# A change to a kernel

A Trainium2 kernel in raw Bass for eight cores. Each change is traced through the code before it is run; then its result is given, and at the end why.

## The inputs

From the reference program:

~~~python
kernel_name = 'mk_seq_postln_d1_jaxref_1024_b21275'
def setup_inputs(seed: int = 0):
    np.random.seed(seed)
    _w = jnp.asarray
    def _L0_attn_setup():
        import jax, jax.numpy as jnp
        import numpy as np
        B, S, D, K = (4, 4096, 1024, 64)
        key = jax.random.key(seed)
        kx, kq, kk, kv, ko = jax.random.split(key, 5)
        scale = 1.0 / np.sqrt(D)
        return {'x': jax.random.normal(kx, (B, S, D), dtype=jnp.float32), 'Wq': jax.random.uniform(kq, (K, D), dtype=jnp.float32, minval=-scale, maxval=scale), 'Wk': jax.random.uniform(kk, (K, D), dtype=jnp.float32, minval=-scale, maxval=scale), 'Wv': jax.random.uniform(kv, (K, D), dtype=jnp.float32, minval=-scale, maxval=scale), 'Wo': jax.random.uniform(ko, (D, K), dtype=jnp.float32, minval=-1.0 / np.sqrt(K), maxval=1.0 / np.sqrt(K))}
    _L0_attn_in = _L0_attn_setup()
    def _L0_ffn_setup():
        import jax, jax.numpy as jnp
        import numpy as np
        B, S, H, E, K, F = (4, 2048, 1024, 8, 512, 4096)
        key = jax.random.key(seed)
        k0, k1, k2, k3 = jax.random.split(key, 4)
        sc = lambda d: 1.0 / np.sqrt(d).astype(np.float32)
        return {'x': jax.random.normal(k0, (B, S, H), jnp.float32), 'Wg': jax.random.normal(k1, (E, H), jnp.float32) * sc(H), 'W1': jax.random.normal(k2, (E, H, F), jnp.float32) * sc(H), 'b1': jnp.zeros((E, F), jnp.float32), 'W2': jax.random.normal(k3, (E, F, H), jnp.float32) * sc(F), 'b2': jnp.zeros((E, H), jnp.float32)}
    _L0_ffn_in = _L0_ffn_setup()
    _d = {
        "L0_attn_x": _L0_attn_in["x"],
        "L0_attn_Wq": _L0_attn_in["Wq"],
        "L0_attn_Wk": _L0_attn_in["Wk"],
        "L0_attn_Wv": _L0_attn_in["Wv"],
        "L0_attn_Wo": _L0_attn_in["Wo"],
        "L0_ffn_Wg": _L0_ffn_in["Wg"],
        "L0_ffn_W1": _L0_ffn_in["W1"],
        "L0_ffn_b1": _L0_ffn_in["b1"],
        "L0_ffn_W2": _L0_ffn_in["W2"],
        "L0_ffn_b2": _L0_ffn_in["b2"],
    }
    _x0 = _d["L0_attn_x"]
    _d["L0_attn_x"] = jax.random.normal(jax.random.fold_in(jax.random.key(seed), 1), (8, 2048, 1024), dtype=_x0.dtype)
    del _x0
    return _d
~~~

## The kernel

This version passes the check below. Parts that the changes do not touch are left out, as marked.

~~~python
import numpy as np
import ml_dtypes
import concourse.bass as bass
import concourse.mybir as mybir
from concourse.bass_utils import run_bass_kernel_spmd
from contextlib import ExitStack
F32 = mybir.dt.float32
BF16 = mybir.dt.bfloat16
I32 = mybir.dt.int32
AF = mybir.ActivationFunctionType
ALU = mybir.AluOpType
IOA = bass.IndirectOffsetOnAxis
AX = mybir.AxisListType.X
S = 2048
D = 1024
HT = 8
E = 8
F = 4096
FT = 32
QD = 64
KSEL = 512
NCH = S // 128
NG = 4
NS = KSEL // 128
EPS = 1e-5
ROUNDS = 10
RING = 14
NPC = 16
T_FFN = FT + 2 * (3 + NS)
V_FFN = 2 * NS
S_ORDER = [[0, 1, 2, 3], [2, 3, 0, 1]]
AM_OFF = [0, 512, 896, 1152]
EARLY = 6
def piece_done(gi):
    e, k = divmod(gi, NPC)
    if k < 8:
        return e * T_FFN + 4 * (k + 1)
    hh, q = divmod(k - 8, 4)
    base = e * T_FFN + FT + hh * (3 + NS)
    return base + (q + 1 if q < 3 else 3 + NS)
def out_done(e, hh, i):
    return e * T_FFN + FT + hh * (3 + NS) + 3 + i + 1
def build_program():
    nc = bass.Bass("TRN2", target_bir_lowering=False)
    def din(name, shape, dt=F32):
        return nc.dram_tensor(name, shape, dt, kind="ExternalInput").ap()
# ... lines 47 to 55 left out
    b2_d = din("b2", [E, D])
# ... lines 57 to 59 left out
    out_d = nc.dram_tensor("out", [S, D], F32, kind="ExternalOutput").ap()
    x1acc = nc.dram_tensor("x1acc", [S, D], F32, kind="Internal").ap()
    x1bf = nc.dram_tensor("x1bf", [S, D], BF16, kind="Internal").ap()
    with ExitStack() as st_:
        def sb(name, shape, dt=F32):
            return st_.enter_context(nc.sbuf_tensor(name, shape, dt))
        def sem(name):
            return st_.enter_context(nc.semaphore(name))
        big0 = sb("big0", [128, FT * 512], BF16)
        ring = sb("ring", [128, RING, 4096], BF16)
        exT2 = [sb(f"exT{i}", [128, HT * KSEL], BF16) for i in range(2)]
        exg = sb("exg", [128, NS, D], BF16)
        outsb = sb("outsb", [128, NS, D], F32)
        pick_a = sb("pick_a", [128, NCH, 128], BF16)
        def h1T(k_):
            return big0[:, k_ * KSEL:(k_ + 1) * KSEL]
        slot = [ring[:, i, :].rearrange("p (j f) -> p j f", j=HT) for i in range(RING)]
        xTf = [big0[:, 8192 * i:8192 * (i + 1)].bitcast(F32).rearrange(
            "p (k t) -> p k t", k=HT) for i in range(2)]
        xTb = [exT2[i][:].rearrange("p (k t) -> p k t", k=HT) for i in range(2)]
        def two_slots(i):
            return ring[:, i:i + 2, :].rearrange("p s f -> p (s f)").bitcast(F32)
        xn = [outsb[:]] + [two_slots(i).rearrange("p (c d) -> p c d", d=D)
                           for i in (8, 10, 12)]
        x2 = ring[:, 2:10, :].rearrange("p s f -> p (s f)").bitcast(F32).rearrange(
            "p (c d) -> p c d", d=D)
        xsel = [t.bitcast(F32).rearrange("p (c d) -> p c d", d=D)
                for t in (exg[:].rearrange("p s d -> p (s d)"), exT2[0][:])]
        pre_f = two_slots(6)
        wkvq_f = pre_f[:, 0:1536]
        woT_f = pre_f[0:QD, 1536:2560]
        woN_f = pre_f[:, 2560:3072].rearrange("p (k m) -> p k m", k=HT)
        part = [pre_f[:, 3072 + 128 * i:3200 + 128 * i] for i in range(2)]
        pre_b = exg[:].rearrange("p s d -> p (s d)")
# ... lines 94 to 117 left out
        ones_b = sb("ones_b", [1, 128], BF16)
# ... lines 119 to 150 left out
        slot_a = sb("slot_a", [128, NCH, E], BF16)
        slot_b = sb("slot_b", [128, NCH, E], BF16)
        pick_b = sb("pick_b", [128, NCH, NS], BF16)
        pay = sb("pay", [128, NCH, NS, 5], BF16)
        dg = sb("dg", [128, NS, 5])
        gsum = sb("gsum", [128, NS])
        G2 = [sb(f"G{i}", [128, NS]) for i in range(2)]
        idx2 = [sb(f"idx{i}", [128, NS], I32) for i in range(2)]
        b1f = sb("b1f", [128, E, FT])
        b2bf2 = [sb(f"b2bf{i}", [1, D], BF16) for i in range(2)]
        cb = sb("cb_s", [128, 1060], BF16)
        cf = sb("cf_s", [128, 128])
        cns = sb("cns", [128, 2])
        step_s = sb("step_s", [128, ROUNDS, 8], I32)
        identb = cb[:, 0:128]
        cmask = cb[:, 128:640]
        same = cb[:, 640:768]
        before = cb[:, 768:896]
        ids_sb = cb[:, 896:928].rearrange("p (c t) -> p c t", t=2)
        iota_s = cb[:, 928:1060]
        identf = cf[:]
        C_EPS = cns[:, 0:1]
        C_NEG = cns[0:QD, 1:2]
# ... lines 174 to 184 left out
        bank = [st_.enter_context(nc.psum_tensor(f"bank{i}", [128, 512], F32))
# ... lines 186 to 197 left out
        PS4 = [bank[2], bank[3], bank[0], bank[1]]
# ... lines 199 to 205 left out
        s_xn = [sem(f"s_xn{g}") for g in range(NG)]
# ... lines 207 to 219 left out
        s_q = sem("s_q")
        s_gx = sem("s_gx")
# ... lines 222 to 235 left out
        s_lgx = sem("s_lgx")
        s_del = sem("s_del")
        s_x1p = sem("s_x1p")
        s_sq = sem("s_sq")
        s_var = sem("s_var")
        s_ln = sem("s_ln")
        s_rstd = sem("s_rstd")
        s_nmr = sem("s_nmr")
        s_lgm = sem("s_lgm")
        s_esm = sem("s_esm")
        s_sm = sem("s_sm")
        s_norm = sem("s_norm")
        s_x1b = sem("s_x1b")
        s_x1st = sem("s_x1st")
        s_probT = sem("s_probT")
        s_cnt = sem("s_cnt")
        s_sum = sem("s_sum")
        s_tot = sem("s_tot")
        s_base = sem("s_base")
        s_slot = sem("s_slot")
        s_slotT = sem("s_slotT")
        s_pick = sem("s_pick")
        s_disp = sem("s_disp")
        s_idx = sem("s_idx")
        s_gat = sem("s_gat")
        s_ext = sem("s_ext")
        s_exe = sem("s_exe")
        s_wld = [sem(f"s_wld{i}") for i in range(RING)]
        s_b2p = [sem("s_b2a"), sem("s_b2b")]
        s_tffn = sem("s_tffn")
        s_vffn = sem("s_vffn")
        s_affn = sem("s_affn")
        s_gsc = sem("s_gsc")
        s_x2ld = [sem(f"s_x2ld{i}") for i in range(NCH)]
        s_var2 = sem("s_var2")
        s_ln2 = sem("s_ln2")
        s_rstd2 = sem("s_rstd2")
        s_shift2 = sem("s_shift2")
        s_norm2 = sem("s_norm2")
        s_ost = sem("s_ost")
        s_xsel = sem("s_xsel")
        s_fvar = sem("s_fvar")
        s_fln = sem("s_fln")
# ... lines 279 to 283 left out
        block = st_.enter_context(nc.Block())
        @block.sync
        def _(sync):
            def load_xT(g):
                if g >= 2:
                    sync.wait_ge(s_gx, g - 1)
                sync.dma_start(out=xTf[g % 2].rearrange("p k t -> p (k t)"),
                               in_=xT_d[g]).then_inc(s_xT[g], 16)
            def load_xn(g):
                sync.dma_start(
                    out=xn[g],
                    in_=x_d[512 * g:512 * (g + 1), :].rearrange("(c p) d -> p c d", p=128),
                ).then_inc(s_xn[g], 16)
            sync.dma_start(out=wg_f.rearrange("p k e -> p (k e)"),
                           in_=wg_d).then_inc(s_wg, 16)
            sync.dma_start(out=wkvq_f, in_=wkvq_d).then_inc(s_wkvq, 16)
            for h, s_half in ((0, s_xT[0]), (1, s_xTh)):
                sync.dma_start(
                    out=xTf[0][:, 4 * h:4 * h + 4, :].rearrange("p k t -> p (k t)"),
                    in_=xT_d[0, :, 2048 * h:2048 * (h + 1)]).then_inc(s_half, 16)
            sync.dma_start(out=cb[:], in_=cb_d).then_inc(s_cst, 16)
            sync.dma_start(out=woN_f.rearrange("p k m -> p (k m)"),
                           in_=woN_d).then_inc(s_woN, 16)
            load_xT(1)
            sync.dma_start(out=woT_f, in_=woT_d).then_inc(s_woT, 16)
            sync.dma_start(out=cf[:], in_=cf_d).then_inc(s_cst, 16)
            load_xn(0)
            load_xT(2)
            load_xn(1)
            load_xT(3)
            load_xn(2)
            load_xn(3)
            for g in range(NG):
                sync.wait_ge(s_norm, 4 * (g + 1))
                sync.dma_start(
                    out=x1acc[512 * g:512 * (g + 1), :].rearrange("(c p) d -> p c d", p=128),
                    in_=xn[g]).then_inc(s_x1st, 16)
            sync.wait_ge(s_gsc, 16 * NS * (E - 1))
            for c in range(NCH):
                if c % 2 == 0:
                    sync.wait_ge(s_tffn, piece_done((E - 1) * NPC + 2 + c // 2))
                sync.dma_start(out=x2[:, c, :],
                               in_=x1acc[128 * c:128 * (c + 1), :]).then_inc(s_x2ld[c], 16)
            for c in range(NCH):
                sync.wait_ge(s_norm2, c + 1)
                sync.dma_start(out=out_d[128 * c:128 * (c + 1), :],
                               in_=x2[:, c, :]).then_inc(s_ost, 16)
            sync.wait_ge(s_ost, 16 * NCH)
        @block.gpsimd
        def _(gpsimd):
            def wload(gi):
                e, k = divmod(gi, NPC)
                if gi >= RING:
                    gpsimd.wait_ge(s_tffn, piece_done(gi - RING))
                src = w1_d[e, k] if k < 8 else w2_d[e, (k - 8) // 4, (k - 8) % 4]
                gpsimd.dma_start(out=ring[:, gi % RING, :],
                                 in_=src).then_inc(s_wld[gi % RING], 16)
            def gathers(e):
                gpsimd.wait_ge(s_idx, e + 1)
                if e > 0:
                    gpsimd.wait_ge(s_ext, NS * e)
                for sN in range(NS):
                    gpsimd.indirect_dma_start(
                        exg[:, sN, :], None,
                        x1bf, IOA(idx2[e % 2][:, sN:sN + 1], 0),
                    ).then_inc(s_gat, 16)
            def b2load(e):
                if e >= 2:
                    gpsimd.wait_ge(s_tffn, out_done(e - 2, 1, NS - 1))
                gpsimd.dma_start(out=b2bf2[e % 2][:],
                                 in_=b2_d[e:e + 1, :]).then_inc(s_b2p[e % 2], 16)
            def scatter_adds(e):
                if e > 0:
                    gpsimd.wait_ge(s_gsc, 16 * NS * e)
                gpsimd.wait_ge(s_vffn, e * V_FFN + V_FFN)
                for sN in range(NS):
                    gpsimd.indirect_dma_start(
                        x1acc, IOA(idx2[e % 2][:, sN:sN + 1], 0),
                        outsb[:, sN, :], None,
                        compute_op=ALU.add,
                    ).then_inc(s_gsc, 16)
            gpsimd.wait_ge(s_woT, 16)
            gpsimd.tensor_copy(woT_b, woT_f).then_inc(s_woTb, 1)
            b2load(0)
            b2load(1)
            def cast_hi(g):
                gpsimd.wait_ge(s_xT[g], 16)
                gpsimd.wait_ge(s_xTc, g)
                if g >= 2:
                    gpsimd.wait_ge(s_q, g - 1)
                gpsimd.tensor_copy(xTb[g % 2][:, 4:8, :],
                                   xTf[g % 2][:, 4:8, :]).then_inc(s_xTc, 1)
            def norm(g):
                gpsimd.wait_ge(s_nmr, g + 1)
                for c in range(4 * g, 4 * g + 4):
                    gpsimd.tensor_scalar(xn[g][:, c % 4, :], xn[g][:, c % 4, :],
                                         rstd1[:, c:c + 1], nmr1[:, c:c + 1],
                                         ALU.mult, ALU.add).then_inc(s_norm, 1)
                gpsimd.wait_ge(s_norm, 4 * (g + 1))
                gpsimd.dma_start(
                    out=x1bf[512 * g:512 * (g + 1), :].rearrange("(c p) d -> p c d", p=128),
                    in_=xn[g]).then_inc(s_x1b, 16)
            cast_hi(1)
            cast_hi(2)
            norm(0)
            cast_hi(3)
            norm(1)
            gpsimd.wait_ge(s_xn[3], 16)
            wload(0)
            wload(1)
            norm(2)
            wload(2)
            wload(3)
            norm(3)
            wload(4)
            wload(5)
            gpsimd.wait_ge(s_x1b, 16 * NG)
            gathers(0)
            wload(6)
            wload(7)
            gpsimd.wait_ge(s_x1st, 16 * NG)
            for gi in range(8, RING):
                wload(gi)
            for gi in range(RING, E * NPC):
                e, k = divmod(gi - RING, NPC)
                wload(gi)
                if k == 0 and e > 0:
                    scatter_adds(e - 1)
                if k == 3 and e + 1 < E:
                    gathers(e + 1)
                if k == 12 and e + 2 < E:
                    b2load(e + 2)
            gpsimd.wait_ge(s_ext, NS * E)
            gpsimd.wait_ge(s_gsc, 16 * NS * (E - 1))
            for sN in range(NS):
                gpsimd.indirect_dma_start(
                    xsel[sN // 2][:, sN % 2, :], None,
                    x1acc, IOA(idx2[(E - 1) % 2][:, sN:sN + 1], 0),
                ).then_inc(s_xsel, 16)
            gpsimd.wait_ge(s_ost, 16 * NCH)
            for i in range(NS):
                sN = S_ORDER[1][i]
                gpsimd.wait_ge(s_fnorm, i + 1)
                gpsimd.indirect_dma_start(
                    out_d, IOA(idx2[(E - 1) % 2][:, sN:sN + 1], 0),
                    outsb[:, sN, :], None,
                ).then_inc(s_fout, 16)
            gpsimd.wait_ge(s_fout, 16 * NS)
        @block.tensor
        def _(tensor):
            def mm_kv(g, lo, hi):
                for kt in range(lo, hi):
                    mm = tensor.matmul(bank[0][:], wkvq_b[:, kt, 0:128], xTb[g % 2][:, kt, :],
                                       start=False, stop=(kt == HT - 1))
                return mm
            def mm_q(g, lo, hi):
                for kt in range(lo, hi):
                    mm = tensor.matmul(bank[1][0:QD, :], wkvq_b[:, kt, 128:192],
                                       xTb[g % 2][:, kt, :],
                                       start=False, stop=(kt == HT - 1))
                return mm
            def bias_kv():
                tensor.matmul(bank[0][:], kbias[:], one_row[:], start=True, stop=False)
            def bias_q():
                tensor.matmul(bank[1][0:QD, :], ones_b[0:1, 0:QD], one_row[:],
                              start=True, stop=False)
            def t_kv(g):
                tensor.wait_ge(s_feat, 2 * g - 1)
                tensor.wait_ge(s_vb, g)
                if g >= 2:
                    tensor.wait_ge(s_x1p, 4 * (g - 2) + 1)
                bias_kv()
                tensor.wait_ge(s_xTb, g + 1)
                mm_kv(g, 0, 4)
                tensor.wait_ge(s_xTc, g + 1)
                mm_kv(g, 4, HT).then_inc(s_kv, 1)
            def t_q(g):
                tensor.wait_ge(s_feat, 2 * g)
                bias_q()
                mm_q(g, 0, HT).then_inc(s_q, 1)
            def t_gate(g):
                if g > 0:
                    tensor.wait_ge(s_part, g)
                    tensor.wait_ge(s_amb, 4 * g)
                for kt in range(HT):
                    for c in range(4):
                        mm = tensor.matmul(gx_ps[32 * c:32 * (c + 1), :], wg_c[:, kt, :],
                                           xTf[g % 2][:, kt, 128 * c:128 * (c + 1)],
                                           start=(kt == 0), stop=(kt == HT - 1))
                mm.then_inc(s_gx, 1)
            def t_am(g):
                tensor.wait_ge(s_feat, 2 * g + 2)
# ... lines 476 to 479 left out
                for c in range(4):
                    mm = tensor.transpose(kvt_ps[:, 128 * c:128 * (c + 1)],
                                          KVb[:, 128 * c:128 * (c + 1)], identb)
                mm.then_inc(s_kvt, 1)
                for j in range(4):
                    mm = tensor.matmul(am_ps[j], KVb[0:QD, 128 * j:128 * (j + 1)],
                                       Qb[g % 2][:, 128 * j:512],
                                       start=True, stop=True)
                mm.then_inc(s_am, 1)
            def t_num(g):
                if g > 0:
# ... lines 491 to 496 left out
                for j in range(4):
                    n = 128 * (4 - j)
                    mm = tensor.matmul(bank[5][0:QD + 1, 128 * j:512], kvt[:, j, 64:129],
                                       amb[:, AM_OFF[j]:AM_OFF[j] + n],
                                       start=(g == 0 and j == 0), stop=(j == 3))
                mm.then_inc(s_num, 1)
                for c in range(4):
                    mm = tensor.matmul(st_ps, kvt[:, c, 0:QD],
                                       kvt[:, c, 64:129], start=(c == 0), stop=(c == 3))
                mm.then_inc(s_st, 1)
            def t_gd(g):
                if g + 1 < NG:
                    tensor.wait_ge(s_feat, 2 * g + 4)
                tensor.wait_ge(s_part, g + 1)
                tensor.transpose(xt_ps, part[g % 2], identf)
                tensor.wait_ge(s_numf, g + 1)
                for c in range(4):
                    mm = tensor.matmul(gd_ps[:, c, :], num_f[:, 128 * c:128 * (c + 1)], gw_e[:],
                                       start=True, stop=True)
                mm.then_inc(s_gd, 1)
            def t_delta(g, c, b):
                tensor.matmul(bank[b][:], num_b[:, 128 * c:128 * (c + 1)],
                              woT_b[:, 0:512], start=True, stop=True)
                tensor.matmul(bank[b + 1][:], num_b[:, 128 * c:128 * (c + 1)],
                              woT_b[:, 512:1024], start=True, stop=True).then_inc(s_del, 1)
            tensor.wait_ge(s_init, 1)
            tensor.wait_ge(s_wgs, 1)
            tensor.matmul(wm_ps, mean_w, wg_s[:], start=True, stop=True).then_inc(s_wgm, 1)
            tensor.wait_ge(s_wb, 1)
            bias_kv()
# ... lines 527 to 531 left out
            mm_kv(0, 4, HT).then_inc(s_kv, 1)
            mm_q(0, 4, HT).then_inc(s_q, 1)
            tensor.wait_ge(s_wgc, 1)
            t_gate(0)
            tensor.wait_ge(s_woN, 16)
            for kt in range(HT):
                mm = tensor.matmul(gw_ps, woN_f[:, kt, :], wg_c[:, kt, 0:E],
                                   start=(kt == 0), stop=(kt == HT - 1))
            mm.then_inc(s_gw, 1)
            tensor.wait_ge(s_cst, 32)
            t_am(0)
# ... lines 543 to 572 left out
            for r in range(ROUNDS):
                tensor.wait_ge(s_cnt, r + 1)
                tensor.matmul(bank[3][:, 0:8], same, cnt[:],
                              start=True, stop=True).then_inc(s_sum, 1)
            tensor.wait_ge(s_tot, 1)
            tensor.matmul(bank[3][:, 0:2], before, tot[:], start=True, stop=True)
            tensor.matmul(bank[3][:, 2:4], same, tot[:],
                          start=True, stop=True).then_inc(s_base, 1)
            tensor.wait_ge(s_slot, 1)
            tensor.transpose(bank[2][:, 0:128], slot_t, identf).then_inc(s_slotT, 1)
            def t_dispatch(e):
                tensor.wait_ge(s_pick, e + 1)
                for c in range(NCH):
                    mm = tensor.matmul(ps_gd, pick_a[:, c, :],
                                       pay[:, c, :, :].rearrange("p s v -> p (s v)"),
                                       start=(c == 0), stop=(c == NCH - 1))
                mm.then_inc(s_disp, 1)
            def t_exT(e, sN):
                if sN == 0:
                    tensor.wait_ge(s_gat, 16 * NS * (e + 1))
                if NS * e + sN >= 2:
                    tensor.wait_ge(s_exe, NS * e + sN - 1)
                for kt in range(HT):
                    mm = tensor.transpose(ps_ex[sN % 2][:, 128 * kt:128 * (kt + 1)],
                                          exg[:, sN, 128 * kt:128 * (kt + 1)], identb)
                mm.then_inc(s_ext, 1)
            t_dispatch(0)
            for sN in range(NS):
                t_exT(0, sN)
            for e in range(E):
                AB = e * FT
                VB = e * V_FFN
                tensor.wait_ge(s_exe, NS * (e + 1))
                for g8 in range(8):
                    if g8 == 2 and e + 1 < E:
                        t_dispatch(e + 1)
                    gi = e * NPC + g8
                    tensor.wait_ge(s_wld[gi % RING], 16 * (gi // RING + 1))
                    for jj in range(4):
                        kk = g8 * 4 + jj
                        if AB + kk - 1 > 0:
                            tensor.wait_ge(s_affn, AB + kk - 1)
                        if kk < 2 and e > 0:
                            tensor.wait_ge(s_vffn, VB - 4 + kk + 1)
                        for kt in range(HT):
                            mm = tensor.matmul(bank[kk % 2][:],
                                               slot[gi % RING][:, kt, 128 * jj:128 * (jj + 1)],
                                               exT2[e % 2][:, kt * KSEL:(kt + 1) * KSEL],
                                               start=(kt == 0), stop=(kt == HT - 1))
                        mm.then_inc(s_tffn, 1)
                tensor.wait_ge(s_b2p[e % 2], 16 * (e // 2 + 1))
                if e > 0:
                    tensor.wait_ge(s_vffn, VB)
                for hh in range(2):
                    for q in range(4):
                        gi = e * NPC + 8 + 4 * hh + q
                        tensor.wait_ge(s_wld[gi % RING], 16 * (gi // RING + 1))
                        if hh == 0:
                            tensor.wait_ge(s_affn, AB + 8 * (q + 1))
                        for i in range(NS):
                            sN = S_ORDER[hh][i] if q == 3 else i
                            if hh == 0 and q == 0 and sN == 2:
                                tensor.wait_ge(s_affn, AB + FT)
                            if hh == 1 and q == 0:
                                tensor.wait_ge(s_vffn, VB + sN + 1)
                            for f in range(8):
                                mm = tensor.matmul(PS4[sN][:],
                                                   h1T(8 * q + f)[:, 128 * sN:128 * (sN + 1)],
                                                   slot[gi % RING][:, f, :],
                                                   start=(q == 0 and f == 0), stop=False)
                            if q == 3:
                                mm = tensor.matmul(PS4[sN][:], ones_b[:],
                                                   b2bf2[e % 2][0:1, 512 * hh:512 * (hh + 1)],
                                                   start=False, stop=True)
                                mm.then_inc(s_tffn, 1)
                        if q < 3:
                            mm.then_inc(s_tffn, 1)
                        if hh == 1 and e + 1 < E:
                            t_exT(e + 1, q)
        @block.vector
        def _(vector):
            vcnt = [0]
            def vg(ins):
                ins.then_inc(s_vself, 1)
                vcnt[0] += 1
                vector.wait_ge(s_vself, vcnt[0])
            def cast_lo(g):
                vector.wait_ge(s_xT[g], 16)
                if g >= 2:
                    vector.wait_ge(s_q, g - 1)
                vector.tensor_copy(xTb[g % 2][:, 0:4, :],
                                   xTf[g % 2][:, 0:4, :]).then_inc(s_xTb, 1)
            def feats(g):
                vector.wait_ge(s_exp, 2 * g + 1)
                if g > 0:
                    vector.wait_ge(s_am, g)
                vector.scalar_tensor_tensor(KVb[0:QD, :], exp_k, 1.0, bank[0][0:QD, :],
                                            ALU.min, ALU.max).then_inc(s_feat, 1)
                vector.wait_ge(s_exp, 2 * g + 2)
                vector.scalar_tensor_tensor(Qb[g % 2], exp_q, 1.0, bank[1][0:QD, :],
                                            ALU.min, ALU.max).then_inc(s_feat, 1)
            def stats_a(g):
                cs = slice(4 * g, 4 * g + 4)
                vg(vector.tensor_tensor(mean1[:, cs], sums[:, cs, 0], sums[:, cs, 1], ALU.add))
                vg(vector.tensor_scalar_mul(mean1[:, cs], mean1[:, cs], 1.0 / D))
                vg(vector.tensor_tensor(msq1[:, cs], mean1[:, cs], mean1[:, cs], ALU.mult))
                vector.wait_ge(s_sq, 4 * g + 4)
                vector.scalar_tensor_tensor(var1[:, cs], ssq[:, cs], 1.0 / D, msq1[:, cs],
                                            ALU.mult, ALU.subtract).then_inc(s_var, 1)
            def stats_b(g):
                cs = slice(4 * g, 4 * g + 4)
                vector.wait_ge(s_rstd, g + 1)
                vector.scalar_tensor_tensor(nmr1[:, cs], mean1[:, cs], -1.0, rstd1[:, cs],
                                            ALU.mult, ALU.mult).then_inc(s_nmr, 1)
                vg(vector.tensor_tensor(
                    lg[:, cs, :], lgx[:, cs, :],
# ... lines 689 to 694 left out
            def stats_c(g):
                cs = slice(4 * g, 4 * g + 4)
                vector.wait_ge(s_esm, g + 1)
                vg(vector.reduce_sum(esum[:, cs].unsqueeze(2), e_sb[:, cs, :], AX))
                vg(vector.reciprocal(erec[:, cs], esum[:, cs]))
                vector.tensor_tensor(
                    sm_sb[:, cs, :], e_sb[:, cs, :],
                    erec[:, cs].unsqueeze(2).broadcast_to((128, 4, E)),
                    ALU.mult).then_inc(s_sm, 1)
            vector.memset(one_row[:], 1.0)
            vector.memset(ones_b[:], 1.0)
# ... lines 706 to 717 left out
            def masks(g):
                vector.wait_ge(s_am, g + 1)
                for j in range(4):
                    n = 128 * (4 - j)
                    vector.tensor_tensor(amb[:, AM_OFF[j]:AM_OFF[j] + n],
                                         am_ps[j], cmask[:, 0:n],
                                         ALU.mult).then_inc(s_amb, 1)
            def x_plus_attn(g, c, b):
                cc = 4 * g + c
                vector.wait_ge(s_del, cc + 1)
                vector.scalar_tensor_tensor(
                    xn[g][:, c, 0:512], bank[b][:], rden[:, cc:cc + 1],
                    xn[g][:, c, 0:512], ALU.mult, ALU.add,
                    accum_out=sums[:, cc, 0:1])
                vector.scalar_tensor_tensor(
                    xn[g][:, c, 512:1024], bank[b + 1][:], rden[:, cc:cc + 1],
                    xn[g][:, c, 512:1024], ALU.mult, ALU.add,
                    accum_out=sums[:, cc, 1:2]).then_inc(s_x1p, 1)
# ... lines 736 to 754 left out
            for g in range(NG):
# ... lines 756 to 774 left out
                vector.tensor_tensor(lgx[:, cs, :], gdr[:, cs, :], xg_ps,
                                     ALU.add).then_inc(s_lgx, 1)
                if g + 2 < NG:
                    cast_lo(g + 2)
                vector.wait_ge(s_xn[g], 16)
                x_plus_attn(g, 0, 0)
                x_plus_attn(g, 1, 5)
# ... lines 782 to 830 left out
            vector.scalar_tensor_tensor(slot_t, gt, 4096.0, eq,
                                        ALU.add, ALU.add).then_inc(s_slot, 1)
            vg(vector.tensor_copy(gsplit[:, :, :, 1], gres))
            vg(vector.tensor_tensor(gsplit[:, :, :, 2], gres, gsplit[:, :, :, 1],
# ... lines 835 to 843 left out
            def picks(e):
                if e > 0:
                    vector.wait_ge(s_disp, e)
                vector.tensor_tensor(
                    pick_a[:],
                    slot_a[:, :, e].unsqueeze(2).broadcast_to((128, NCH, 128)),
                    iota_s[:, 0:128].unsqueeze(1).broadcast_to((128, NCH, 128)),
                    ALU.is_equal)
                vg(vector.tensor_tensor(
                    pick_b[:],
                    slot_b[:, :, e].unsqueeze(2).broadcast_to((128, NCH, NS)),
                    iota_s[:, 128:128 + NS].unsqueeze(1).broadcast_to((128, NCH, NS)),
                    ALU.is_equal))
                vector.tensor_tensor(
                    pay[:, :, :, 0:2],
                    pick_b[:].unsqueeze(3).broadcast_to((128, NCH, NS, 2)),
                    ids_sb.unsqueeze(2).broadcast_to((128, NCH, NS, 2)),
                    ALU.mult)
                vector.tensor_tensor(
                    pay[:, :, :, 2:5],
                    pick_b[:].unsqueeze(3).broadcast_to((128, NCH, NS, 3)),
                    gsplit[:, :, e, :].unsqueeze(2).broadcast_to((128, NCH, NS, 3)),
                    ALU.mult).then_inc(s_pick, 1)
            def slots_of(e):
                if e >= 2:
                    vector.wait_ge(s_gsc, 16 * NS * (e - 1))
                vector.wait_ge(s_disp, e + 1)
                vg(vector.tensor_copy(dg[:].rearrange("p s v -> p (s v)"), ps_gd))
                vector.scalar_tensor_tensor(idx2[e % 2][:], dg[:, :, 1], 128.0,
                                            dg[:, :, 0], ALU.mult,
                                            ALU.add).then_inc(s_idx, 1)
                vg(vector.tensor_tensor(gsum[:], dg[:, :, 2], dg[:, :, 3], ALU.add))
                vg(vector.tensor_tensor(G2[e % 2][:], gsum[:], dg[:, :, 4], ALU.add))
            picks(0)
            slots_of(0)
            for e in range(E - 1):
                picks(e + 1)
                slots_of(e + 1)
                for hh in range(2):
                    for i in range(NS):
                        sN = S_ORDER[hh][i]
                        if hh == 0 and i == 0 and e > 0:
                            vector.wait_ge(s_gsc, 16 * NS * e)
                        vector.wait_ge(s_tffn, out_done(e, hh, i))
                        vector.tensor_scalar(outsb[:, sN, 512 * hh:512 * (hh + 1)],
                                             PS4[sN][:], G2[e % 2][:, sN:sN + 1],
                                             None, ALU.mult).then_inc(s_vffn, 1)
            def stats2(c):
                vector.wait_ge(s_x2ld[c], 16)
                vector.bn_stats(half_st[:, c, 0:6], x2[:, c, 0:512])
                vg(vector.bn_stats(half_st[:, c, 6:12], x2[:, c, 512:1024]))
                vector.bn_aggr(mv[:, c, :], half_st[:, c, :]).then_inc(s_var2, 1)
            def shift_of(c):
                vector.wait_ge(s_rstd2, c + 1)
                vector.scalar_tensor_tensor(shift2[:, c:c + 1], mv[:, c, 0:1], -1.0,
                                            rstd2[:, c:c + 1], ALU.mult,
                                            ALU.mult).then_inc(s_shift2, 1)
            def last_half(hh, i):
                e = E - 1
                sN = S_ORDER[hh][i]
                hs = slice(512 * hh, 512 * (hh + 1))
                vector.wait_ge(s_tffn, out_done(e, hh, i))
                vector.scalar_tensor_tensor(outsb[:, sN, hs], PS4[sN][:],
                                            G2[e % 2][:, sN:sN + 1],
                                            xsel[sN // 2][:, sN % 2, hs],
                                            ALU.mult, ALU.add).then_inc(s_vffn, 1)
                vector.wait_ge(s_vffn, e * V_FFN + NS * hh + i + 1)
                vg(vector.bn_stats(fin_st[:, sN, 6 * hh:6 * hh + 6], outsb[:, sN, hs]))
            EARLY_CH = 12
            stats2(0)
            for c in range(EARLY_CH):
                stats2(c + 1)
                shift_of(c)
            vector.wait_ge(s_xsel, 16 * NS)
            for i in range(NS):
                last_half(0, i)
            for c in range(EARLY_CH, NCH):
                if c + 1 < NCH:
                    stats2(c + 1)
                shift_of(c)
            def fin_var(i):
                sN = S_ORDER[1][i]
                last_half(1, i)
                vector.bn_aggr(fin_mv[:, sN, :], fin_st[:, sN, :]).then_inc(s_fvar, 1)
            fin_var(0)
            for i in range(NS):
                sN = S_ORDER[1][i]
                if i + 1 < NS:
                    fin_var(i + 1)
                vector.wait_ge(s_frstd, i + 1)
                vector.scalar_tensor_tensor(fin_shift[:, sN:sN + 1], fin_mv[:, sN, 0:1], -1.0,
                                            fin_rstd[:, sN:sN + 1], ALU.mult,
                                            ALU.mult).then_inc(s_fshift, 1)
        @block.scalar
        def _(scalar):
# ... lines 939 to 942 left out
            def exp_kv(g):
                scalar.wait_ge(s_kv, g + 1)
                if g > 0:
                    scalar.wait_ge(s_feat, 2 * g)
                scalar.activation(exp_k, bank[0][0:QD, :], AF.Exp,
                                  bias=C_NEG).then_inc(s_exp, 1)
                if g > 0:
                    scalar.wait_ge(s_am, g)
                scalar.activation(KVb[QD:128, :], bank[0][QD:128, :],
                                  AF.Copy).then_inc(s_vb, 1)
            def exp_of_q(g):
                scalar.wait_ge(s_q, g + 1)
                scalar.activation(exp_q, bank[1][0:QD, :], AF.Exp,
                                  bias=C_NEG).then_inc(s_exp, 1)
            def parts(g):
                scalar.wait_ge(s_gx, g + 1)
                if g >= 2:
                    scalar.wait_ge(s_gd, g - 1)
                scalar.activation(part[g % 2], gx_ps, AF.Copy).then_inc(s_part, 1)
            def squares(g, c):
                cc = 4 * g + c
                scalar.wait_ge(s_x1p, cc + 1)
                if cc > 0:
                    scalar.wait_ge(s_sq, cc)
                scalar.activation(sq_scr[:], xn[g][:, c, :], AF.Square,
                                  accum_out=ssq[:, cc:cc + 1]).then_inc(s_sq, 1)
            def rstd_of_x1(g):
                cs = slice(4 * g, 4 * g + 4)
                scalar.wait_ge(s_var, g + 1)
                scalar.activation(ln1[:, cs], var1[:, cs], AF.Ln,
                                  bias=C_EPS).then_inc(s_ln, 1)
                scalar.wait_ge(s_ln, g + 1)
                scalar.activation(rstd1[:, cs], ln1[:, cs], AF.Exp,
                                  scale=-0.5).then_inc(s_rstd, 1)
            def e_soft(g):
                cs = slice(4 * g, 4 * g + 4)
                scalar.wait_ge(s_lgm, g + 1)
                scalar.activation(e_sb[:, cs, :], lg[:, cs, :], AF.Exp).then_inc(s_esm, 1)
# ... lines 981 to 1017 left out
            def a_exT(e):
                for sN in range(NS):
                    scalar.wait_ge(s_ext, NS * e + sN + 1)
                    scalar.activation(
                        exT2[e % 2][:].rearrange("p (k s) -> p k s", k=HT)[
                            :, :, 128 * sN:128 * (sN + 1)],
                        ps_ex[sN % 2].rearrange("p (k s) -> p k s", k=HT),
                        AF.Copy).then_inc(s_exe, 1)
            a_exT(0)
            scalar.wait_ge(s_b1, 16)
            for e in range(E):
                for kk in range(FT):
                    scalar.wait_ge(s_tffn, e * T_FFN + kk + 1)
                    scalar.activation(h1T(kk), bank[kk % 2][:], AF.Gelu_apprx_tanh,
                                      bias=b1f[:, e, kk:kk + 1]).then_inc(s_affn, 1)
                if e + 1 < E:
                    a_exT(e + 1)
            def rstd_of(c):
                scalar.wait_ge(s_var2, c + 1)
                scalar.activation(lnv[:, c:c + 1], mv[:, c, 1:2], AF.Ln,
                                  bias=C_EPS).then_inc(s_ln2, 1)
                scalar.wait_ge(s_ln2, c + 1)
                scalar.activation(rstd2[:, c:c + 1], lnv[:, c:c + 1], AF.Exp,
                                  scale=-0.5).then_inc(s_rstd2, 1)
# ... lines 1042 to 1049 left out
            def fin_rstd_of(i):
                sN = S_ORDER[1][i]
                scalar.wait_ge(s_fvar, i + 1)
                scalar.activation(fin_ln[:, sN:sN + 1], fin_mv[:, sN, 1:2], AF.Ln,
                                  bias=C_EPS).then_inc(s_fln, 1)
                scalar.wait_ge(s_fln, i + 1)
                scalar.activation(fin_rstd[:, sN:sN + 1], fin_ln[:, sN:sN + 1], AF.Exp,
                                  scale=-0.5).then_inc(s_frstd, 1)
# ... lines 1058 to 1065 left out
def _consts():
# ... lines 1067 to 1071 left out
    before = same & (i[:, None] // E < i[None, :] // E)
    t = i[:, None] + 128 * np.arange(NCH)[None, :]
    ids = np.stack([t % 128, t // 128], axis=-1).reshape(128, NCH * 2)
    iota = np.tile(np.concatenate([i, np.arange(NS)])[None, :], (128, 1))
# ... lines 1076 to 1078 left out
    step = np.tile(step.reshape(1, 8 * ROUNDS), (128, 1)).astype(np.int32)
    return dict(cb=cb, cf=cf, step=step)
def _rows_by_tile(w):
    n, m = w.shape
    return np.ascontiguousarray(
        w.reshape(n // 128, 128, m).transpose(1, 0, 2)).reshape(128, -1)
def _w1_tiles(w1):
    w = np.asarray(w1).reshape(E, 8, 128, 8, 512)
    return np.ascontiguousarray(w.transpose(0, 3, 2, 1, 4)).reshape(E, 8, 128, 4096)
def _w2_tiles(w2):
    w = np.asarray(w2).reshape(E, 4, 8, 128, 2, 512)
    return np.ascontiguousarray(w.transpose(0, 4, 1, 3, 2, 5)).reshape(E, 2, 4, 128, 4096)
def kernel(L0_attn_x, L0_attn_Wq, L0_attn_Wk, L0_attn_Wv, L0_attn_Wo,
           L0_ffn_Wg, L0_ffn_W1, L0_ffn_b1, L0_ffn_W2, L0_ffn_b2):
    x = np.asarray(L0_attn_x)
    B = x.shape[0]
# ... lines 1095 to 1118 left out
~~~

## The check

Each version is built for the chip and then run in the instruction-level simulator with its race detector on. The run must end, and the outputs must be finite and agree with the reference within bounds. A version can fail by a data race, a semaphore race, a deadlock, NaN or inf, wrong values, a read of memory that it has not written, or a refusal by the build. The simulator fills memory that was never written with NaN and refuses most reads of bytes that still belong to an earlier tile.

## Change 1, to the kernel above

~~~diff
--- before.py
+++ after.py
@@ -81,6 +81,8 @@
             return ring[:, i:i + 2, :].rearrange("p s f -> p (s f)").bitcast(F32)
         xn = [outsb[:]] + [two_slots(i).rearrange("p (c d) -> p c d", d=D)
                            for i in (8, 10, 12)]
+        x1b = [t.rearrange("p (c d) -> p c d", d=D)
+               for t in (big0[:, 0:4096], big0[:, 4096:8192], exT2[0][:], exT2[1][:])]
         x2 = ring[:, 2:10, :].rearrange("p s f -> p (s f)").bitcast(F32).rearrange(
             "p (c d) -> p c d", d=D)
         xsel = [t.bitcast(F32).rearrange("p (c d) -> p c d", d=D)
@@ -157,7 +159,8 @@
         G2 = [sb(f"G{i}", [128, NS]) for i in range(2)]
         idx2 = [sb(f"idx{i}", [128, NS], I32) for i in range(2)]
         b1f = sb("b1f", [128, E, FT])
-        b2bf2 = [sb(f"b2bf{i}", [1, D], BF16) for i in range(2)]
+        b2bf = sb("b2bf", [1, D], BF16)
+        b2bc = sb("b2bc", [128, D], BF16)
         cb = sb("cb_s", [128, 1060], BF16)
         cf = sb("cf_s", [128, 128])
         cns = sb("cns", [128, 2])
@@ -246,7 +249,8 @@
         s_sm = sem("s_sm")
         s_norm = sem("s_norm")
         s_x1b = sem("s_x1b")
-        s_x1st = sem("s_x1st")
+        s_nb = sem("s_nb")
+        s_x1st = [sem(f"s_x1st{g}") for g in range(NG)]
         s_probT = sem("s_probT")
         s_cnt = sem("s_cnt")
         s_sum = sem("s_sum")
@@ -261,7 +265,10 @@
         s_ext = sem("s_ext")
         s_exe = sem("s_exe")
         s_wld = [sem(f"s_wld{i}") for i in range(RING)]
-        s_b2p = [sem("s_b2a"), sem("s_b2b")]
+        s_b2p = sem("s_b2p")
+        s_b2m = sem("s_b2m")
+        s_b2c = sem("s_b2c")
+        s_b2v = sem("s_b2v")
         s_tffn = sem("s_tffn")
         s_vffn = sem("s_vffn")
         s_affn = sem("s_affn")
@@ -317,7 +324,11 @@
                 sync.wait_ge(s_norm, 4 * (g + 1))
                 sync.dma_start(
                     out=x1acc[512 * g:512 * (g + 1), :].rearrange("(c p) d -> p c d", p=128),
-                    in_=xn[g]).then_inc(s_x1st, 16)
+                    in_=xn[g]).then_inc(s_x1st[g], 16)
+                sync.wait_ge(s_nb, 4 * (g + 1))
+                sync.dma_start(
+                    out=x1bf[512 * g:512 * (g + 1), :].rearrange("(c p) d -> p c d", p=128),
+                    in_=x1b[g]).then_inc(s_x1b, 16)
             sync.wait_ge(s_gsc, 16 * NS * (E - 1))
             for c in range(NCH):
                 if c % 2 == 0:
@@ -348,10 +359,9 @@
                         x1bf, IOA(idx2[e % 2][:, sN:sN + 1], 0),
                     ).then_inc(s_gat, 16)
             def b2load(e):
-                if e >= 2:
-                    gpsimd.wait_ge(s_tffn, out_done(e - 2, 1, NS - 1))
-                gpsimd.dma_start(out=b2bf2[e % 2][:],
-                                 in_=b2_d[e:e + 1, :]).then_inc(s_b2p[e % 2], 16)
+                if e > 0:
+                    gpsimd.wait_ge(s_b2m, 2 * e)
+                gpsimd.dma_start(out=b2bf[:], in_=b2_d[e:e + 1, :]).then_inc(s_b2p, 16)
             def scatter_adds(e):
                 if e > 0:
                     gpsimd.wait_ge(s_gsc, 16 * NS * e)
@@ -365,7 +375,6 @@
             gpsimd.wait_ge(s_woT, 16)
             gpsimd.tensor_copy(woT_b, woT_f).then_inc(s_woTb, 1)
             b2load(0)
-            b2load(1)
             def cast_hi(g):
                 gpsimd.wait_ge(s_xT[g], 16)
                 gpsimd.wait_ge(s_xTc, g)
@@ -379,30 +388,36 @@
                     gpsimd.tensor_scalar(xn[g][:, c % 4, :], xn[g][:, c % 4, :],
                                          rstd1[:, c:c + 1], nmr1[:, c:c + 1],
                                          ALU.mult, ALU.add).then_inc(s_norm, 1)
+                if g < 2:
+                    gpsimd.wait_ge(s_gx, 3)
+                else:
+                    gpsimd.wait_ge(s_q, g + 1)
                 gpsimd.wait_ge(s_norm, 4 * (g + 1))
-                gpsimd.dma_start(
-                    out=x1bf[512 * g:512 * (g + 1), :].rearrange("(c p) d -> p c d", p=128),
-                    in_=xn[g]).then_inc(s_x1b, 16)
+                for c in range(4):
+                    gpsimd.tensor_copy(x1b[g][:, c, :], xn[g][:, c, :]).then_inc(s_nb, 1)
             cast_hi(1)
             cast_hi(2)
+            cast_hi(3)
+            gpsimd.wait_ge(s_xn[3], 16)
+            for gi in range(4):
+                wload(gi)
             norm(0)
-            cast_hi(3)
             norm(1)
-            gpsimd.wait_ge(s_xn[3], 16)
-            wload(0)
-            wload(1)
             norm(2)
-            wload(2)
-            wload(3)
-            norm(3)
+            gpsimd.wait_ge(s_del, 4 * NG)
             wload(4)
             wload(5)
+            gpsimd.wait_ge(s_x1st[1], 16)
+            wload(8)
+            wload(9)
+            norm(3)
             gpsimd.wait_ge(s_x1b, 16 * NG)
             gathers(0)
             wload(6)
             wload(7)
-            gpsimd.wait_ge(s_x1st, 16 * NG)
-            for gi in range(8, RING):
+            for g in range(NG):
+                gpsimd.wait_ge(s_x1st[g], 16)
+            for gi in range(10, RING):
                 wload(gi)
             for gi in range(RING, E * NPC):
                 e, k = divmod(gi - RING, NPC)
@@ -411,8 +426,8 @@
                     scatter_adds(e - 1)
                 if k == 3 and e + 1 < E:
                     gathers(e + 1)
-                if k == 12 and e + 2 < E:
-                    b2load(e + 2)
+                if k == 8 and e + 1 < E:
+                    b2load(e + 1)
             gpsimd.wait_ge(s_ext, NS * E)
             gpsimd.wait_ge(s_gsc, 16 * NS * (E - 1))
             for sN in range(NS):
@@ -596,6 +611,27 @@
                     mm = tensor.transpose(ps_ex[sN % 2][:, 128 * kt:128 * (kt + 1)],
                                           exg[:, sN, 128 * kt:128 * (kt + 1)], identb)
                 mm.then_inc(s_ext, 1)
+            def t_b2(e, hh):
+                tensor.wait_ge(s_b2p, 16 * (e + 1))
+                if 2 * e + hh > 0:
+                    tensor.wait_ge(s_b2c, 2 * e + hh)
+                tensor.matmul(bank[7][:], ones_b[:], b2bf[0:1, 512 * hh:512 * (hh + 1)],
+                              start=True, stop=True).then_inc(s_b2m, 1)
+            def t_last_half():
+                e = E - 1
+                for i in range(NS):
+                    sN = S_ORDER[1][i]
+                    tensor.wait_ge(s_vffn, e * V_FFN + sN + 1)
+                    for q in range(4):
+                        gi = e * NPC + 12 + q
+                        tensor.wait_ge(s_wld[gi % RING], 16 * (gi // RING + 1))
+                        for f in range(8):
+                            mm = tensor.matmul(PS4[sN][:],
+                                               h1T(8 * q + f)[:, 128 * sN:128 * (sN + 1)],
+                                               slot[gi % RING][:, f, :],
+                                               start=(q == 0 and f == 0),
+                                               stop=(q == 3 and f == 7))
+                    mm.then_inc(s_tffn, 4 if i == 0 else 1)
             t_dispatch(0)
             for sN in range(NS):
                 t_exT(0, sN)
@@ -606,6 +642,8 @@
                 for g8 in range(8):
                     if g8 == 2 and e + 1 < E:
                         t_dispatch(e + 1)
+                    if g8 == 3 or g8 == 5:
+                        t_b2(e, (g8 - 3) // 2)
                     gi = e * NPC + g8
                     tensor.wait_ge(s_wld[gi % RING], 16 * (gi // RING + 1))
                     for jj in range(4):
@@ -620,10 +658,12 @@
                                                exT2[e % 2][:, kt * KSEL:(kt + 1) * KSEL],
                                                start=(kt == 0), stop=(kt == HT - 1))
                         mm.then_inc(s_tffn, 1)
-                tensor.wait_ge(s_b2p[e % 2], 16 * (e // 2 + 1))
                 if e > 0:
                     tensor.wait_ge(s_vffn, VB)
                 for hh in range(2):
+                    if e == E - 1 and hh == 1:
+                        t_last_half()
+                        continue
                     for q in range(4):
                         gi = e * NPC + 8 + 4 * hh + q
                         tensor.wait_ge(s_wld[gi % RING], 16 * (gi // RING + 1))
@@ -639,16 +679,16 @@
                                 mm = tensor.matmul(PS4[sN][:],
                                                    h1T(8 * q + f)[:, 128 * sN:128 * (sN + 1)],
                                                    slot[gi % RING][:, f, :],
-                                                   start=(q == 0 and f == 0), stop=False)
+                                                   start=(q == 0 and f == 0),
+                                                   stop=(q == 3 and f == 7))
                             if q == 3:
-                                mm = tensor.matmul(PS4[sN][:], ones_b[:],
-                                                   b2bf2[e % 2][0:1, 512 * hh:512 * (hh + 1)],
-                                                   start=False, stop=True)
                                 mm.then_inc(s_tffn, 1)
                         if q < 3:
                             mm.then_inc(s_tffn, 1)
-                        if hh == 1 and e + 1 < E:
-                            t_exT(e + 1, q)
+                        if e + 1 < E and hh == 0 and q == 3:
+                            t_exT(e + 1, 0)
+                        if e + 1 < E and hh == 1 and q < 3:
+                            t_exT(e + 1, q + 1)
         @block.vector
         def _(vector):
             vcnt = [0]
@@ -874,20 +914,37 @@
                                             ALU.add).then_inc(s_idx, 1)
                 vg(vector.tensor_tensor(gsum[:], dg[:, :, 2], dg[:, :, 3], ALU.add))
                 vg(vector.tensor_tensor(G2[e % 2][:], gsum[:], dg[:, :, 4], ALU.add))
+            def b2_copy(e):
+                for hh in range(2):
+                    hs = slice(512 * hh, 512 * (hh + 1))
+                    vector.wait_ge(s_b2m, 2 * e + hh + 1)
+                    vector.tensor_copy(b2bc[:, hs], bank[7][:]).then_inc(s_b2c, 1)
+            def b2_fill(e):
+                vector.wait_ge(s_b2c, 2 * e + 2)
+                for sN in range(NS):
+                    vector.tensor_scalar(outsb[:, sN, :], b2bc[:], G2[e % 2][:, sN:sN + 1],
+                                         None, ALU.mult).then_inc(s_b2v, 1)
             picks(0)
             slots_of(0)
             for e in range(E - 1):
                 picks(e + 1)
+                b2_copy(e)
                 slots_of(e + 1)
+                if e > 0:
+                    vector.wait_ge(s_gsc, 16 * NS * e)
+                else:
+                    for g in range(NG):
+                        vector.wait_ge(s_x1st[g], 16)
+                b2_fill(e)
+                vector.wait_ge(s_b2v, NS * (e + 1))
                 for hh in range(2):
                     for i in range(NS):
                         sN = S_ORDER[hh][i]
-                        if hh == 0 and i == 0 and e > 0:
-                            vector.wait_ge(s_gsc, 16 * NS * e)
+                        hs = slice(512 * hh, 512 * (hh + 1))
                         vector.wait_ge(s_tffn, out_done(e, hh, i))
-                        vector.tensor_scalar(outsb[:, sN, 512 * hh:512 * (hh + 1)],
-                                             PS4[sN][:], G2[e % 2][:, sN:sN + 1],
-                                             None, ALU.mult).then_inc(s_vffn, 1)
+                        vector.scalar_tensor_tensor(outsb[:, sN, hs], PS4[sN][:],
+                                                    G2[e % 2][:, sN:sN + 1], outsb[:, sN, hs],
+                                                    ALU.mult, ALU.add).then_inc(s_vffn, 1)
             def stats2(c):
                 vector.wait_ge(s_x2ld[c], 16)
                 vector.bn_stats(half_st[:, c, 0:6], x2[:, c, 0:512])
@@ -909,12 +966,19 @@
                                             ALU.mult, ALU.add).then_inc(s_vffn, 1)
                 vector.wait_ge(s_vffn, e * V_FFN + NS * hh + i + 1)
                 vg(vector.bn_stats(fin_st[:, sN, 6 * hh:6 * hh + 6], outsb[:, sN, hs]))
-            EARLY_CH = 12
+            EARLY_CH = 8
+            b2_copy(E - 1)
+            vector.wait_ge(s_xsel, 16 * NS)
+            vector.wait_ge(s_b2c, 2 * E)
+            for sN in range(NS):
+                xs = xsel[sN // 2][:, sN % 2, :]
+                vector.scalar_tensor_tensor(xs, b2bc[:], G2[(E - 1) % 2][:, sN:sN + 1], xs,
+                                            ALU.mult, ALU.add).then_inc(s_b2v, 1)
             stats2(0)
             for c in range(EARLY_CH):
                 stats2(c + 1)
                 shift_of(c)
-            vector.wait_ge(s_xsel, 16 * NS)
+            vector.wait_ge(s_b2v, NS * E)
             for i in range(NS):
                 last_half(0, i)
             for c in range(EARLY_CH, NCH):
~~~

### Trace

1. Hunks in order.
 - `x1b`: four bf16 staging views over `big0[:, 0:8192]`, `exT2[0]` and `exT2[1]`.
 - `b2bf2` (two [1, D] bf16) becomes `b2bf` [1, D] and `b2bc` [128, D]: 4 KiB per partition either way, since a short tile still reserves its bytes on every partition.
 - Semaphores: new `s_nb`, per-group `s_x1st`, `s_b2p` (one), `s_b2m`, `s_b2c`, `s_b2v`.
 - sync: x1bf stores move here and read `x1b`.
 - gpsimd: `b2load`, `norm`, the prologue order, wload 0-5, 8 and 9 earlier, b2load at k == 8.
 - tensor: `t_b2` into bank[7], `t_last_half`, no b2 matmul in PS4, t_exT one place earlier.
 - vector: `b2_copy`, `b2_fill`, accumulating eviction, `EARLY_CH` 8, xsel pre-add.

2. Does `x1b[0]` or `x1b[1]` overwrite live data? `big0[:, 0:8192]` is xTf[0], holding groups 0 and 2. norm(0) and norm(1) wait `s_gx` 3, so t_gate(2) has finished reading it. The other group-2 readers are the two casts. cast_hi(2) completed before cast_hi(3), which waits `s_xTc` 3. cast_lo(2) is on vector before group 0's x_plus_attn, and norm(0) waits `s_nmr` 1, issued after that. load_xT(2) precedes its readers. Every reader is covered.

3. `x1b[2]` is exT2[0] = xTb[0], and norm(2) waits `s_q` 3; the third mm_q is group 2's last read. `x1b[3]` is xTb[1], with `s_q` 4. Shapes: 4096 elements = 4 × 1024. Later writers are a_exT(0) into exT2[0], gelu into big0 and a_exT(1) into exT2[1]. All descend from gathers(0), which follows `gpsimd.wait_ge(s_x1b, 16 * NG)`: all four stores landed. A total of 64 cannot be met by a partial set.

4. Store operands: each norm makes four `tensor_copy` with `s_nb`, after `s_norm` 4(g+1). sync waits `s_nb` 4, 8, 12, 16 before the stores. bf16 to bf16 needs no cast, and the Trainium skill's DMA page ties only casting to the GpSimd queue. Legal.

5. Is wload(8)/(9) early enough to overwrite xn[1]? Those slots are xn[1]. Its readers are the x1acc store, closed by `s_x1st[1]`, and norm(1)'s copies on gpsimd. Program order alone is not a barrier between Q7 cores. However, norm(2) waits `s_norm` 12, set by tensor_scalars issued after those copies; each core finishes its share of an instruction before starting the next, so that completion implies the copies' completion. Squares of group 1 precede `s_nmr` 2. Slots 10-13 follow both `s_x1b` 64 and all four `s_x1st`.

6. Slots 0-3 now load after `s_xn[3]` and cast_hi(3), before norm(0); slots 4 and 5 after `s_del` 16. pre_f is slots 6 and 7, xn is 8-13. Views that may lie in slots 0-5 would be declared in lines 94-117, left out. Formerly slots 0 and 1 were written after norm(1), 2 and 3 after norm(2). No printed line reads slots 0-3 in the prologue; this remains an unseen residue.

7. Prologue deadlock? `s_gx` 3 needs xT(2), whose load waits `s_gx` 1, and masks; none needs a norm. `s_del` 16 before norm(3) needs group 3's deltas and x_plus_attn, whose printed waits do not name norm(3). `s_x1st[1]` needs sync to pass `s_nb` 4 and `s_norm` 8, both set earlier on gpsimd. No cycle printed.

8. b2 chain, e = 0: b2load(0) gives `s_b2p` 16; t_b2(0,0) at g8 = 3 gives `s_b2m` 1; vector copies, `s_b2c` 1; t_b2(0,1) at g8 = 5 waits that, gives `s_b2m` 2; copy, `s_b2c` 2. b2load(1) at k = 8 waits `s_b2m` 2, so b2bf is free. For e = 7: b2load(7) comes at gi - 14 = 104, gi = 118 < 128, after `s_b2m` 14. Bank 7 is rewritten only after `s_b2c`, so the engines never meet on this traffic. The maps for ps_gd and ps_ex are in left-out lines.

9. Does placing b2_copy(e) before slots_of(e+1) close a cycle? gathers(e+1) at k = 3 waits `s_idx` e+2, which now needs t_b2(e,1) at g8 = 5. Weights needed there run to piece 16e+4. At loop e, k = 3 gpsimd has issued pieces through 16e+17. b2load(e) was issued in loop e-1. b2_fill(e) waits `s_gsc` 64e, from scatter_adds(e-1) at loop e, k = 0, already ahead. t_exT(e+1,0) at hh = 0, q = 3 needs that gather, and tensor has passed g8 = 5 by then. t_exT sN = 2 waits `s_exe` 4(e+1)+1, which scalar reaches after the 32 gelus, already emitted. No hang.

10. outsb: b2_fill(0) overwrites xn[0] after every `s_x1st`; norm(0)'s copies are long complete through gathers(0). For e > 0 `s_gsc` 64e frees it. `vector.wait_ge(s_b2v, NS * (e + 1))` orders fill before the in-place `scalar_tensor_tensor`. That has one PSUM input, legal. b2bc is rewritten only after that wait. The value is acc·G + b2·G, equal to (acc + b2)·G up to rounding.

11. Tail: xsel is waited with `s_xsel` 64 and `s_b2c` 16, then updated in place; `s_b2v` reaches 28 + 4 = 32 = NS·E before last_half. exT2[0] belongs to expert 6 and exg is past `s_ext` 32. stats2(8) needs x2ld[8], gated by piece 6 of expert 7, independent of vector evictions.

12. t_last_half: order 2, 3, 0, 1 and wait 7·8 + sN + 1, matching half-0 evictions in order 0-3. Pieces 12-15 are slots 12, 13, 0, 1, outside x2's 2-9. Increments 4, 1, 1, 1 give offsets 4, 5, 6, 7 = `out_done(7, 1, i)`. The main page of the Trainium skill lists compute semaphores as stepping by 1, so the step of 4 carries some build risk. The numbers are consistent, and nothing printed shows a refusal of 4.

13. PS4 without the bias: start at q = 0, f = 0 and stop at q = 3, f = 7, one group per bank. The half-1 start waits the half-0 eviction. The increments still total seven.

14. Weighing: no certain fault is found. The riskiest new access is the x1b staging over xTf[0], closed by `gpsimd.wait_ge(s_gx, 3)` together with `s_nmr`. Remaining doubts are the hidden use of slots 0-3 (a race), bank 7's other occupants, and the increment of 4. A pass is forecast.

Verdict before the run: it passes the check (chance of passing: 72 in 100).

### Result

The version passed the check. It also gave the right result on a Trainium2 chip.

## Why change 1 passed

A near version failed with a semaphore race:

~~~text
SemaphoreRace: Pool (I-194) waits for semaphore $157 s_x1st >= 32, which can be met by SP (I-64) (incremented it to 16), SP (I-68) (incremented it to 32) and also by SP (I-68) (incremented it to 32), SP (I-72) (incremented it to 48): on hardware the wait may pass after either.
~~~

From that version to this one:

~~~diff
--- before.py
+++ after.py
@@ -251,5 +251,5 @@
         s_x1b = sem("s_x1b")
         s_nb = sem("s_nb")
-        s_x1st = sem("s_x1st")
+        s_x1st = [sem(f"s_x1st{g}") for g in range(NG)]
         s_probT = sem("s_probT")
         s_cnt = sem("s_cnt")
@@ -325,5 +325,5 @@
                 sync.dma_start(
                     out=x1acc[512 * g:512 * (g + 1), :].rearrange("(c p) d -> p c d", p=128),
-                    in_=xn[g]).then_inc(s_x1st, 16)
+                    in_=xn[g]).then_inc(s_x1st[g], 16)
                 sync.wait_ge(s_nb, 4 * (g + 1))
                 sync.dma_start(
@@ -408,5 +408,5 @@
             wload(4)
             wload(5)
-            gpsimd.wait_ge(s_x1st, 32)
+            gpsimd.wait_ge(s_x1st[1], 16)
             wload(8)
             wload(9)
@@ -416,5 +416,6 @@
             wload(6)
             wload(7)
-            gpsimd.wait_ge(s_x1st, 16 * NG)
+            for g in range(NG):
+                gpsimd.wait_ge(s_x1st[g], 16)
             for gi in range(10, RING):
                 wload(gi)
@@ -933,5 +934,6 @@
                     vector.wait_ge(s_gsc, 16 * NS * e)
                 else:
-                    vector.wait_ge(s_x1st, 16 * NG)
+                    for g in range(NG):
+                        vector.wait_ge(s_x1st[g], 16)
                 b2_fill(e)
                 vector.wait_ge(s_b2v, NS * (e + 1))
~~~

The place that broke in the near version was the early refill of ring slots 8 and 9. They back `xn[1]`, which a DMA on sync stores to `x1acc`, so `wload(8)` and `wload(9)` need a wait for that one store. The near version kept one `s_x1st` for all four stores and waited `s_x1st >= 32` in the middle of the stream.

Its message names the pairs: SP I-64 and I-68 bring the count to 16 and 32, but I-68 and I-72 are also listed as able to meet the wait, which "may pass after either". I-64, I-68 and I-72 are the `x1acc` stores of groups 0, 1 and 2: only that loop on sync increments `s_x1st`, in group order, and these bring it to 16, 32 and 48. The rule comes from the message, and the Trainium skill's DMA page gives the ground: a DMA's 16 engines finish independently, so increments of a later DMA sharing the semaphore can fill the count before an earlier one has landed.

Here each group has its own semaphore, and `gpsimd.wait_ge(s_x1st[1], 16)` can be met only by group 1's store in full. The kernel before the change was safe with one semaphore because its only wait was `gpsimd.wait_ge(s_x1st, 16 * NG)`: 64 is the total of all four, so no subset reaches it. `s_x1b` is still shared and still waited only at that total.

The trace in hindsight. Step 5 met the deciding line: it closes the store of `xn[1]` with `s_x1st[1]`, though without saying why a per-group semaphore is needed; step 3 gives the matching argument for `s_x1b` at 64. Step 4 overstates the page it cites, which ties accumulation as well as casting to the GpSimd queue; the moved store needs neither. Step 12's doubt about `mm.then_inc(s_tffn, 4 if i == 0 else 1)` is settled: the build took it, and its counts 4, 5, 6, 7 match `out_done(7, 1, i)`. The doubts of steps 6 and 8 about slots 0 to 5 and bank 7's other occupants rested on left-out lines; the simulator reported no race there, and the chip run gave the right result. Step 7 also rested on printed waits only; the run ended.

To carry over. When a change adds a wait in the middle of a series of DMAs that share one semaphore, check that every increment that the awaited value does not count is ordered after the wait or after the increments that it counts; otherwise give the transfer its own semaphore, or wait for the total of all the increments.
